# A change to a kernel

A Trainium2 kernel in Tile for eight cores. Each change is traced through the code before it is run; then its result is given, and at the end why.

## The inputs

From the reference program:

~~~python
kernel_name = 'mk_adaln_d1_jaxref_r4_600426'
_drawn_inputs = setup_float32
def setup_float32(seed: int=0):
    np.random.seed(seed)
    _w = jnp.asarray
    def _L0_attn_setup():
        import jax, jax.numpy as jnp
        import numpy as np
        D_MODEL = 256
        N_HEADS = 16
        D_HEAD = 64
        B, S = (8, 256)
        EPS = 1.1920929e-07
        key = jax.random.key(0)
        k1, k2, k3 = jax.random.split(key, 3)
        x = jax.random.normal(k1, (B, S, D_MODEL), dtype=jnp.float32)
        W_qkv = jax.random.normal(k2, (3 * N_HEADS * D_HEAD, D_MODEL), dtype=jnp.float32) * 0.02
        b_qkv = jnp.zeros((3 * N_HEADS * D_HEAD,), dtype=jnp.float32)
        W_o = jax.random.normal(k3, (D_MODEL, N_HEADS * D_HEAD), dtype=jnp.float32) * 0.02
        b_o = jnp.zeros((D_MODEL,), dtype=jnp.float32)
        return {'x': x, 'W_qkv': W_qkv, 'b_qkv': b_qkv, 'W_o': W_o, 'b_o': b_o}
    _L0_attn_in = _L0_attn_setup()
    def _L0_ffn_setup():
        import jax, jax.numpy as jnp
        import numpy as np
        B, S, D, H, E = (8, 512, 256, 1024, 16)
        key = jax.random.key(0)
        ks = jax.random.split(key, 4)
        sd = 1.0 / np.sqrt(D).astype(np.float32)
        sh = 1.0 / np.sqrt(H).astype(np.float32)
        return {'x': jax.random.normal(ks[0], (B, S, D), jnp.float32), 'Wg': jax.random.normal(ks[1], (D, E), jnp.float32) * sd, 'bg': jnp.zeros((E,), jnp.float32), 'W1': jax.random.normal(ks[2], (E, D, H), jnp.float32) * sd, 'b1': jnp.zeros((E, H), jnp.float32), 'W2': jax.random.normal(ks[3], (E, H, D), jnp.float32) * sh, 'b2': jnp.zeros((E, D), jnp.float32)}
    _L0_ffn_in = _L0_ffn_setup()
    _L0_c = _w((lambda *s: np.random.randn(*s).astype(np.float32) * 0.05)(4, 256))
    _L0_wmod = _w((lambda *s: np.random.randn(*s).astype(np.float32) * 0.05)(256, 6 * 256) * 256 ** (-0.5))
    _d = {'L0_attn_x': _L0_attn_in['x'], 'L0_attn_W_qkv': _L0_attn_in['W_qkv'], 'L0_attn_b_qkv': _L0_attn_in['b_qkv'], 'L0_attn_W_o': _L0_attn_in['W_o'], 'L0_attn_b_o': _L0_attn_in['b_o'], 'L0_ffn_Wg': _L0_ffn_in['Wg'], 'L0_ffn_bg': _L0_ffn_in['bg'], 'L0_ffn_W1': _L0_ffn_in['W1'], 'L0_ffn_b1': _L0_ffn_in['b1'], 'L0_ffn_W2': _L0_ffn_in['W2'], 'L0_ffn_b2': _L0_ffn_in['b2'], 'L0_c': _L0_c, 'L0_wmod': _L0_wmod}
    _x0 = _d['L0_attn_x']
    _d['L0_attn_x'] = jax.random.normal(jax.random.fold_in(jax.random.key(0), 1), (4, 1024, 256), dtype=_x0.dtype)
    del _x0
    return _d
def setup_float32(seed=0):
    import zlib
    import numpy as np
    out = dict(_drawn_inputs(seed))
    spreads = {'L0_attn_b_qkv': (0.0, 0.333),
     'L0_attn_b_o': (0.0, 0.296),
     'L0_ffn_bg': (0.0, 0.501),
     'L0_ffn_b1': (0.0, 0.8),
     'L0_ffn_b2': (0.0, 0.8)}
    factors = {'L0_attn_W_qkv': 4.907}
    for name, (base, spread) in spreads.items():
        noise = np.random.default_rng([zlib.crc32(name.encode()), seed]).standard_normal(out[name].shape)
        drawn = base * np.exp(spread * noise) if base else spread * noise
        out[name] = jnp.asarray(drawn.astype(out[name].dtype))
    for name, factor in factors.items():
        out[name] = (out[name] * factor).astype(out[name].dtype)
    return out
def setup_inputs():
    return {k: jnp.asarray(v).astype(jnp.bfloat16) for k, v in setup_float32(0).items()}
~~~

## The kernel

This version passes the check below.

~~~python
from contextlib import ExitStack
import ml_dtypes
import numpy as np
import concourse.bass as bass
from concourse import mybir
BF = mybir.dt.bfloat16
F32 = mybir.dt.float32
I32 = mybir.dt.int32
ALU = mybir.AluOpType
ACTF = mybir.ActivationFunctionType
AX = mybir.AxisListType
GROUPS = [list(range(8))]
BIG = -1.0e30
def input_shard_spec():
    all8 = ("core_a", "core_b", "hbm")
    return {
        "L0_attn_x": (("core_a", "core_b"), None, None),
        "L0_attn_W_qkv": ("hbm", None),
        "L0_attn_b_qkv": ("hbm",),
        "L0_ffn_W1": (all8, None, None),
        "L0_ffn_b1": (all8, None),
        "L0_ffn_W2": (all8, None, None),
        "L0_ffn_b2": (all8, None),
    }
def const_bf16():
    c = np.zeros((128, 1024), np.float32)
    k = np.arange(128)
    c[:, 0:128] = np.eye(128)
    for p in range(128):
        for half in range(2):
            r = half * 64 + (p % 64)
            c[p, 128 + half * 128 : 256 + half * 128] = k > r
            c[p, 384 + half * 128 + r] = BIG
    c[:, 640:768] = 1.0
    c[:, 768:896] = k[:, None] < k[None, :]
    c[:, 896:1024] = k[None, :]
    return c.astype(ml_dtypes.bfloat16)
CF_ID, CF_RE, CF_E, CF_R32, CF_R64, CF_BASE, CF_S, CF_R512, CF_N = 0, 128, 144, 208, 272, 336, 400, 402, 914
def const_f32():
    c = np.zeros((128, CF_N), np.float32)
    c[:, CF_ID : CF_ID + 128] = np.eye(128)
    c[:, CF_RE : CF_RE + 16] = 16 - np.arange(16)
    c[:, CF_E : CF_E + 64] = np.tile(np.arange(16) * 256.0, 4)
    c[:, CF_R32 : CF_R32 + 64] = np.tile(np.arange(32) != 0, 2)
    c[:, CF_R64 : CF_R64 + 64] = np.tile(np.arange(16) != 0, 4)
    tt = np.arange(32)
    c[:, CF_BASE : CF_BASE + 64] = np.tile(((tt % 8) * 4 + tt // 8) * 128.0, 2)
    p = np.arange(128)
    c[:, CF_S] = p
    c[:, CF_S + 1] = p + 128
    c[:, CF_R512 : CF_R512 + 512] = np.tile(np.arange(32) != 0, 16)
    return c
def kernel(tc, ins, outs):
    with ExitStack() as st:
        build(tc, ins, outs, st)
def build(tc, ins, outs, st):
    nc = tc.nc
    V, A, P, G, S = nc.vector, nc.scalar, nc.tensor, nc.gpsimd, nc.sync
    out = outs[0]
    x, Wqkv, bqkv = ins["L0_attn_x"], ins["L0_attn_W_qkv"], ins["L0_attn_b_qkv"]
    Wo, bo = ins["L0_attn_W_o"], ins["L0_attn_b_o"]
    Wg, bg = ins["L0_ffn_Wg"], ins["L0_ffn_bg"]
    W1, b1, W2, b2 = ins["L0_ffn_W1"], ins["L0_ffn_b1"], ins["L0_ffn_W2"], ins["L0_ffn_b2"]
    cin, wmod = ins["L0_c"], ins["L0_wmod"]
    cb_d = nc.inline_tensor(const_bf16())
    cf_d = nc.inline_tensor(const_f32())
    cst = st.enter_context(tc.sbuf_pool(name="cst", bufs=1))
    wk = st.enter_context(tc.sbuf_pool(name="wk", bufs=3))
    pep = st.enter_context(tc.sbuf_pool(name="pep", bufs=10))
    ps = st.enter_context(tc.psum_pool(name="ps", bufs=3))
    pz = st.enter_context(tc.psum_pool(name="pz", bufs=2))
    slots = {
        "hT": "s1", "zall": "s1", "x_sb": "s2", "x1": "s2", "y": "s3", "y2": "s3", "sq": "s4", "xg": "s4",
        "rr": "s5", "sbr": "s5", "h2f": "s5", "wm": "s6", "yT": "s6", "wq": "s7", "woT": "s7", "wT": "s8",
        "cal": "s8", "wo": "s9", "tf": "s9", "qT0": "q0", "qT1": "q1", "qT2": "q2", "qT3": "q3", "kT0": "k0",
        "kT1": "k1", "kT2": "k2", "kT3": "k3", "h2": "q0", "hs": "q1", "hg": "q2", "hgT": "q3", "ysb": "k0",
        "yg": "k1", "fo": "k2", "ct": "k3", "vv": "vv", "h1": "vv", "zT0": "z0", "pin": "z0",
    }
    def T(shape, dt, name):
        return cst.tile(shape, dt, name=name, tag=slots.get(name, name))
    def PS(shape, dt, name):
        return ps.tile(shape, dt, name=name, tag="s")
    def PZ(shape, dt, name):
        return pz.tile(shape, dt, name=name, tag="z")
    c_sb = T([4, 256], BF, "c_sb")
    A.dma_start(out=c_sb[:], in_=cin[:, :])
    x_sb = T([128, 8, 256], BF, "x_sb")
    xv = x[0].rearrange("(t p) d -> p t d", p=128)
    for q in range(4):
        S.dma_start(out=x_sb[:, 2 * q : 2 * q + 2], in_=xv[:, 2 * q : 2 * q + 2])
    cb = T([128, 1024], BF, "cb")
    A.dma_start(out=cb[:], in_=cb_d[:, :])
    wm = T([128, 2, 1536], BF, "wm")
    wmv = wmod[:, :].rearrange("(k p) n -> p k n", p=128)
    A.dma_start(out=wm[:, :, 0:512], in_=wmv[:, :, 0:512])
    wq = T([128, 3, 4, 256], BF, "wq")
    wqv = Wqkv[:, :].rearrange("(b p j) d -> j p b d", p=128, j=3)
    for j in range(3):
        S.dma_start(out=wq[:, j], in_=wqv[j])
    brow = T([1, 1536], BF, "brow")
    A.dma_start(out=brow[:], in_=bqkv[:].unsqueeze(0))
    cf = T([128, CF_N], F32, "cf")
    S.dma_start(out=cf[:], in_=cf_d[:, :])
    S.dma_start(out=wm[:, :, 512:1536], in_=wmv[:, :, 512:1536])
    wo = T([128, 2, 1024], BF, "wo")
    S.dma_start(out=wo[:], in_=Wo[:, :].rearrange("(k p) f -> p k f", p=128))
    wgb = T([128, 2, 16], BF, "wgb")
    S.dma_start(out=wgb[:], in_=Wg[:, :].rearrange("(k p) e -> p k e", p=128))
    bgb = T([128, 16], BF, "bgb")
    S.dma_start(out=bgb[:], in_=bg[:].unsqueeze(0).to_broadcast([128, 16]))
    bob = T([128, 256], BF, "bob")
    S.dma_start(out=bob[:], in_=bo[:].unsqueeze(0).to_broadcast([128, 256]))
    b1r = T([16, 128], BF, "b1r")
    S.dma_start(out=b1r[:], in_=b1[:, :].rearrange("e (m p) -> (e m) p", p=128))
    b2b = T([128, 2, 256], BF, "b2b")
    S.dma_start(out=b2b[:], in_=b2[:, :].unsqueeze(0).to_broadcast([128, 2, 256]))
    w1 = T([128, 2, 2, 1024], BF, "w1")
    w2 = T([128, 2, 8, 256], BF, "w2")
    for e in range(2):
        S.dma_start(out=w1[:, e], in_=W1[e].rearrange("(k p) h -> p k h", p=128))
        S.dma_start(out=w2[:, e], in_=W2[e].rearrange("(m p) d -> p m d", p=128))
    idb = cb[:, 0:128]
    mskA = cb[:, 128:384].rearrange("p (h k) -> p h k", h=2)
    mskB = cb[:, 384:640].rearrange("p (h k) -> p h k", h=2)
    oneb, trib, iorow = cb[:, 640:768], cb[:, 768:896], cb[:, 896:1024]
    idf = cf[:, CF_ID : CF_ID + 128]
    eps5 = T([128, 2], F32, "eps5")
    V.memset(eps5[:, 0:1], 1e-5)
    V.memset(eps5[:, 1:2], 1.1920929e-07)
    A.preload_act_table_set("natural_log_exp_and_others")
    pidv = V.partition_id()
    pc = PZ([128, 2, 4], BF, "pc")
    for k in range(2):
        P.transpose(pc[:, k], c_sb[:, k * 128 : k * 128 + 128], idb[0:4, 0:4])
    sg = T([128, 3, 8], F32, "sg")
    pcv = pc[:].rearrange("p k b -> p (k b)")
    A.activation(out=sg[:, 0], in_=pcv, func=ACTF.Exp, scale=-1.0)
    V.tensor_scalar_add(out=sg[:, 0], in0=sg[:, 0], scalar1=1.0)
    V.reciprocal(out=sg[:, 1], in_=sg[:, 0])
    V.tensor_mul(out=sg[:, 2], in0=sg[:, 1], in1=pcv)
    sT = T([128, 3, 2, 4], BF, "sT")
    sTv = sT[:].rearrange("p s k b -> p s (k b)")
    V.tensor_copy(out=sTv[:, 0], in_=sg[:, 2])
    V.tensor_sub(out=sg[:, 0], in0=sg[:, 2], in1=sTv[:, 0])
    V.tensor_copy(out=sTv[:, 1], in_=sg[:, 0])
    V.tensor_sub(out=sg[:, 1], in0=sg[:, 0], in1=sTv[:, 1])
    V.tensor_copy(out=sTv[:, 2], in_=sg[:, 1])
    modT = T([128, 12, 4], F32, "modT")
    def mod_part(c0, c1):
        pm = PZ([128, 8, 12], F32, "pm")
        for c in range(c0, c1):
            for k in range(2):
                P.matmul(
                    pm[:, c - c0], lhsT=wm[:, k, c * 128 : c * 128 + 128], rhs=sT[:, :, k],
                    start=(k == 0), stop=(k == 1),
                )
        V.tensor_reduce(
            out=modT[:, c0:c1], in_=pm[:, 0 : c1 - c0].rearrange("p c (s b) -> p c b s", s=3), axis=AX.X, op=ALU.add
        )
    mod_part(0, 4)
    mo = T([128, 4], F32, "mo")
    V.tensor_copy(out=mo[:].unsqueeze(2), in_=modT[:, 0:4, bass.ds(pidv // 2, 1)])
    V.tensor_scalar_add(out=mo[:, 2:4], in0=mo[:, 2:4], scalar1=1.0)
    bs = T([128, 8, 6], F32, "bs")
    mv = T([128, 8, 2], F32, "mv")
    rs = T([128, 8], F32, "rs")
    y = T([128, 8, 256], BF, "y")
    hT = T([128, 2, 1024], F32, "hT")
    sq = T([128, 2, 1024], BF, "sq")
    hn = T([128, 2, 1024], BF, "hn")
    rr = T([128, 1024], F32, "rr")
    for hf in range(2):
        t0 = hf * 4
        for t in range(t0, t0 + 4):
            V.bn_stats(out=bs[:, t], in_=x_sb[:, t])
            V.bn_aggr(out=mv[:, t], in_=bs[:, t])
        A.activation(out=rs[:, t0 : t0 + 4], in_=mv[:, t0 : t0 + 4, 1], func=ACTF.Ln, bias=eps5[:, 0:1])
        A.activation(out=rs[:, t0 : t0 + 4], in_=rs[:, t0 : t0 + 4], func=ACTF.Exp, scale=-0.5)
        for t in range(t0, t0 + 4):
            V.tensor_scalar(
                out=y[:, t], in0=x_sb[:, t], scalar1=mv[:, t, 0:1], scalar2=rs[:, t : t + 1],
                op0=ALU.subtract, op1=ALU.mult,
            )
        cs = slice(hf * 512, hf * 512 + 512)
        py = PS([128, 2, 4, 128], BF, "py")
        for k in range(2):
            for t in range(4):
                P.transpose(py[:, k, t], y[:, t0 + t, k * 128 : k * 128 + 128], idb)
        for k in range(2):
            src = py[:, k].rearrange("p t q -> p (t q)")
            if k == 0:
                V.tensor_scalar(
                    out=hT[:, k, cs], in0=src, scalar1=mo[:, 2 + k : 3 + k], scalar2=mo[:, k : k + 1],
                    op0=ALU.mult, op1=ALU.add,
                )
                A.activation(out=sq[:, k, cs], in_=hT[:, k, cs], func=ACTF.Square)
            else:
                A.activation(
                    out=hT[:, k, cs], in_=src, func=ACTF.Identity, scale=mo[:, 2 + k : 3 + k], bias=mo[:, k : k + 1]
                )
                G.tensor_mul(out=sq[:, k, cs], in0=hT[:, k, cs], in1=hT[:, k, cs])
        pr = PZ([128, 512], F32, "pr")
        for k in range(2):
            P.matmul(pr[:], lhsT=oneb, rhs=sq[:, k, cs], start=(k == 0), stop=(k == 1))
        A.activation(out=rr[:, cs], in_=pr[:], func=ACTF.Ln, scale=1.0 / 256, bias=eps5[:, 1:2])
        A.activation(out=rr[:, cs], in_=rr[:, cs], func=ACTF.Exp, scale=-0.5)
        for k in range(2):
            eng = V if k == 0 else G
            eng.tensor_mul(out=hn[:, k, cs], in0=hT[:, k, cs], in1=rr[:, cs])
    wT = T([128, 3, 2, 512], BF, "wT")
    def w_transpose(j):
        pw = PS([128, 2, 512], BF, "pw")
        for k in range(2):
            for b in range(4):
                P.transpose(pw[:, k, b * 128 : b * 128 + 128], wq[:, j, b, k * 128 : k * 128 + 128], idb)
        A.copy(out=wT[:, j], in_=pw[:])
    for j in range(3):
        w_transpose(j)
    pb = PS([128, 520], F32, "pb")
    bv3 = brow[:].rearrange("o (f j) -> o j f", j=3)
    P.matmul(pb[:, 0:512], lhsT=oneb[0:1, :], rhs=bv3[:, 2], start=True, stop=True)
    for j in range(2):
        for b in range(4):
            P.matmul(
                pb[:, 512 + j * 4 + b : 513 + j * 4 + b], lhsT=bv3[:, j, b * 128 : b * 128 + 128],
                rhs=oneb[0:1, 0:1], start=True, stop=True,
            )
    bvb = T([128, 520], F32, "bvb")
    V.tensor_copy(out=bvb[:], in_=pb[:])
    qT = [T([128, 1024], BF, f"qT{p}") for p in range(4)]
    kT = [T([128, 1024], BF, f"kT{p}") for p in range(4)]
    vv = T([128, 8, 512], BF, "vv")
    def proj_qk(p, j, h):
        dst = (qT, kT)[j][p]
        pq = PZ([128, 512], F32, "pq")
        for k in range(2):
            P.matmul(
                pq[:], lhsT=wT[:, j, k, p * 128 : p * 128 + 128], rhs=hn[:, k, h * 512 : h * 512 + 512],
                start=(k == 0), stop=(k == 1),
            )
        bcol = bvb[:, 512 + j * 4 + p : 513 + j * 4 + p]
        if j == 0:
            A.activation(out=dst[:, h * 512 : h * 512 + 512], in_=pq[:], func=ACTF.Identity, bias=bcol)
        else:
            V.tensor_scalar_add(out=dst[:, h * 512 : h * 512 + 512], in0=pq[:], scalar1=bcol)
    def proj_v(t):
        pv = PZ([128, 512], F32, "pv")
        for k in range(2):
            P.matmul(
                pv[:], lhsT=hn[:, k, t * 128 : t * 128 + 128], rhs=wT[:, 2, k], start=(k == 0), stop=(k == 1),
            )
        V.tensor_tensor(out=vv[:, t], in0=pv[:], in1=bvb[:, 0:512], op=ALU.add)
    zT = [T([128, 1024], BF, f"zT{p}") for p in range(4)]
    zall = T([128, 4, 8, 128], BF, "zall")
    def exchange(dst, src, pattern, kind="rearrange"):
        with tc.collective(replica_groups=GROUPS, shared_outs=[dst], sems=1) as cc:
            inc = cc.remote_dma_broadcast_einops(dst, src, remote_sem=cc.sems[0], **{kind: pattern})
            cc.wait_inc(cc.sems[0], inc, acquire=[dst])
    xo8 = T([128, 8, 256], BF, "xo8")
    exchange(xo8[:], x_sb[:], "R p S f -> S p R f")
    class Pair:
        def __init__(self, p):
            self.p = p
            self.sm = wk.tile([128, 8, 2], F32, name="sm")
            self.rc = wk.tile([128, 8, 2], F32, name="rc")
            self.vs = wk.tile([128, 8, 2, 64], BF, name="vs")
            self.pes = []
        def scores(self, i):
            p = self.p
            N = 1024 - 128 * i
            nm = wk.tile([128, 2], F32, name="nm")
            pe = pep.tile([128, 2, 1024], BF, name="pe", tag="pe")
            self.pes.append(pe)
            if i < 4:
                ap = [PS([128, 1024], F32, "st")[:, 0:N] for _ in range(2)]
            else:
                s2 = PS([128, 2, 512], F32, "st2")
                ap = [s2[:, h, 0:N] for h in range(2)]
            ks = slice(i * 128, i * 128 + 128)
            for m in range(2):
                for h in range(2):
                    hs = slice(h * 64, h * 64 + 64)
                    P.matmul(
                        ap[h][:, m * 64 : m * 64 + 64], lhsT=mskA[hs, m], rhs=mskB[hs, m, m * 64 : m * 64 + 64],
                        start=(m == 0), stop=False, skip_group_check=True,
                    )
            for c0 in range(0, N, 512):
                c1 = min(N, c0 + 512)
                for h in range(2):
                    hs = slice(h * 64, h * 64 + 64)
                    P.matmul(
                        ap[h][:, c0:c1], lhsT=kT[p][hs, ks], rhs=qT[p][hs, i * 128 + c0 : i * 128 + c1],
                        start=(c0 > 0), stop=True, skip_group_check=True,
                    )
            if i < 4:
                for h in range(2):
                    V.tensor_reduce(out=nm[:, h : h + 1], in_=ap[h], axis=AX.X, op=ALU.max, negate=True)
            else:
                V.tensor_reduce(out=nm[:], in_=s2[:, :, 0:N], axis=AX.X, op=ALU.max, negate=True)
            for h in range(2):
                A.activation(
                    out=pe[:, h, 0:N], in_=ap[h], func=ACTF.Exp, bias=nm[:, h : h + 1],
                    accum_out=self.sm[:, i, h : h + 1],
                )
        def scale_v(self, i0, i1):
            n, p = i1 - i0, self.p
            V.reciprocal(out=self.rc[:, i0:i1], in_=self.sm[:, i0:i1])
            G.tensor_mul(
                out=self.vs[:, i0:i1],
                in0=vv[:, i0:i1, p * 128 : p * 128 + 128].rearrange("p i (h d) -> p i h d", h=2),
                in1=self.rc[:, i0:i1].unsqueeze(3).to_broadcast([128, n, 2, 64]),
            )
        def pv(self, half, i0, i1):
            q0 = half * 512
            last = 3 if half == 0 else 7
            if i0 == 0:
                self.zp = PZ([128, 512], F32, "zp")
            for i in range(i0, i1):
                a = max(q0, i * 128)
                for h in range(2):
                    P.matmul(
                        self.zp[h * 64 : h * 64 + 64, a - q0 : 512], lhsT=self.vs[:, i, h],
                        rhs=self.pes[i][:, h, a - i * 128 : q0 + 512 - i * 128],
                        start=(i == 0), stop=(i == last), skip_group_check=True,
                    )
            if i1 == last + 1:
                V.tensor_copy(out=zT[self.p][:, q0 : q0 + 512], in_=self.zp[:])
        def send(self):
            p = self.p
            exchange(zall[:, p], zT[p][:].rearrange("p (s q) -> p s q", s=8), "R p S q -> S p R q")
    prev = None
    def attn(p):
        nonlocal prev
        c = Pair(p)
        c.scores(0)
        if prev is not None:
            prev.pv(1, 4, 8)
            prev.send()
        c.scores(1)
        if p == 0:
            for t in range(4):
                proj_v(t)
        if p < 3:
            for j in range(2):
                c.scores(2 + j)
                for h in range(2):
                    proj_qk(p + 1, j, h)
        else:
            c.scores(2)
            c.scores(3)
        c.scale_v(0, 4)
        c.scores(4)
        c.pv(0, 0, 4)
        c.scores(5)
        if p == 0:
            for t in range(4, 8):
                proj_v(t)
        c.scores(6)
        c.pv(1, 0, 4)
        c.scores(7)
        c.scale_v(4, 8)
        prev = c
    for j in range(2):
        for h in range(2):
            proj_qk(0, j, h)
    attn(0)
    mod_part(4, 12)
    mr = T([128, 4, 4, 2], F32, "mr")
    mt = T([128, 3, 8], F32, "mt")
    mch = lambda v: modT[:, 2 * v : 2 * v + 2, :].rearrange("p k b -> p b k")
    for slot, vsrc in ((0, 2), (3, 5)):
        m3 = mt[:].rearrange("p s (b k) -> p s b k", k=2)
        V.tensor_scalar(out=m3[:, 0], in0=mch(vsrc), scalar1=0.0, scalar2=None, op0=ALU.is_ge)
        V.tensor_scalar_max(out=m3[:, 1], in0=mch(vsrc), scalar1=0.25)
        V.tensor_scalar_min(out=m3[:, 2], in0=mch(vsrc), scalar1=-0.25)
        V.tensor_sub(out=m3[:, 1], in0=m3[:, 1], in1=m3[:, 2])
        V.tensor_mul(out=m3[:, 1], in0=m3[:, 1], in1=m3[:, 0])
        V.tensor_add(out=mr[:, slot], in0=m3[:, 1], in1=m3[:, 2])
    V.tensor_scalar_add(out=mr[:, 1], in0=mch(4), scalar1=1.0)
    V.tensor_copy(out=mr[:, 2], in_=mch(3))
    pmr = PZ([32, 128], F32, "pmr")
    P.transpose(pmr[:], mr[:].rearrange("p v b k -> p (v b k)"), idf)
    mrow = T([32, 128], F32, "mrow")
    V.tensor_copy(out=mrow[:], in_=pmr[:])
    mod_d = nc.dram_tensor("mod_d", [32, 128], F32)
    S.dma_start(out=mod_d[:, :], in_=mrow[:])
    bc = T([128, 4, 4, 256], F32, "bc")
    S.dma_start(
        out=bc[:].rearrange("p v b d -> p (v b d)"),
        in_=mod_d[:, :].rearrange("a b -> (a b)").unsqueeze(0).to_broadcast([128, 4096]),
    )
    wgf = T([128, 2, 16], F32, "wgf")
    V.tensor_copy(out=wgf[:], in_=wgb[:])
    wgm = T([128, 4, 2, 16], F32, "wgm")
    sbr = T([128, 4, 2, 128], F32, "sbr")
    G.tensor_copy(out=sbr[:], in_=mr[:, 2].unsqueeze(3).to_broadcast([128, 4, 2, 128]))
    pcs = PZ([128, 4, 16], F32, "pcs")
    for b in range(4):
        for k in range(2):
            V.tensor_scalar_mul(out=wgm[:, b, k], in0=wgf[:, k], scalar1=mr[:, 1, b, k : k + 1])
            P.matmul(pcs[:, b], lhsT=sbr[:, b, k], rhs=wgf[:, k], start=(k == 0), stop=(k == 1))
    lc = T([128, 4, 16], F32, "lc")
    V.tensor_add(out=lc[:], in0=pcs[:], in1=bgb[:].unsqueeze(1).to_broadcast([128, 4, 16]))
    woT = T([128, 8, 256], BF, "woT")
    for g in range(2):
        pw = PS([128, 4, 256], BF, "pwo")
        for c in range(4):
            for k in range(2):
                P.transpose(
                    pw[:, c, k * 128 : k * 128 + 128], wo[:, k, (g * 4 + c) * 128 : (g * 4 + c) * 128 + 128], idb
                )
        A.copy(out=woT[:, g * 4 : g * 4 + 4], in_=pw[:])
    pb1 = PZ([128, 16], BF, "pb1")
    P.transpose(pb1[:], b1r[:], idb[0:16, 0:16])
    b1T = T([128, 2, 8], F32, "b1T")
    V.tensor_copy(out=b1T[:], in_=pb1[:].rearrange("p (e m) -> p e m", e=2))
    xg = T([128, 4, 256], F32, "xg")
    G.tensor_mul(out=xg[:], in0=bc[:, 0], in1=bob[:].unsqueeze(1).to_broadcast([128, 4, 256]))
    G.tensor_add(out=xg[:], in0=xg[:], in1=xo8[:].rearrange("p (b h) f -> p b h f", h=2)[:, :, 0])
    for p in range(1, 4):
        attn(p)
    prev.pv(1, 4, 8)
    prev.send()
    pp = [PS([128, 2, 512], F32, f"pp{g}") for g in range(2)]
    for p in range(4):
        for b in range(4):
            for hh in range(2):
                P.matmul(
                    pp[b // 2][:, b % 2, 0:256], lhsT=zall[:, p, 2 * b + hh], rhs=woT[:, hh * 4 + p],
                    start=(p == 0 and hh == 0), stop=(p == 3 and hh == 1),
                )
    x1 = T([128, 4, 256], F32, "x1")
    y2 = T([128, 4, 256], F32, "y2")
    h2f = T([128, 4, 256], F32, "h2f")
    h2 = T([128, 4, 256], BF, "h2")
    bs2 = T([128, 4, 6], F32, "bs2")
    mv2 = T([128, 4, 2], F32, "mv2")
    rs2 = T([128, 4], F32, "rs2")
    yT = T([128, 4, 2, 128], F32, "yT")
    plg = PZ([128, 4, 16], F32, "plg")
    for b in range(4):
        V.tensor_mul(out=x1[:, b], in0=pp[b // 2][:, b % 2, 0:256], in1=bc[:, 0, b])
        V.tensor_add(out=x1[:, b], in0=x1[:, b], in1=xg[:, b])
        V.bn_stats(out=bs2[:, b], in_=x1[:, b])
        V.bn_aggr(out=mv2[:, b], in_=bs2[:, b])
        A.activation(out=rs2[:, b : b + 1], in_=mv2[:, b, 1:2], func=ACTF.Ln, bias=eps5[:, 0:1])
        A.activation(out=rs2[:, b : b + 1], in_=rs2[:, b : b + 1], func=ACTF.Exp, scale=-0.5)
        V.tensor_scalar(
            out=y2[:, b], in0=x1[:, b], scalar1=mv2[:, b, 0:1], scalar2=rs2[:, b : b + 1],
            op0=ALU.subtract, op1=ALU.mult,
        )
        pyt = PZ([128, 2, 128], F32, "pyt")
        for k in range(2):
            P.transpose(pyt[:, k], y2[:, b, k * 128 : k * 128 + 128], idf)
        A.copy(out=yT[:, b], in_=pyt[:])
        for k in range(2):
            P.matmul(plg[:, b], lhsT=yT[:, b, k], rhs=wgm[:, b, k], start=(k == 0), stop=(k == 1))
        G.tensor_mul(out=h2f[:, b], in0=y2[:, b], in1=bc[:, 1, b])
        G.tensor_add(out=h2[:, b], in0=h2f[:, b], in1=bc[:, 2, b])
    bc16 = lambda ap: ap.unsqueeze(2).to_broadcast([128, 4, 16])
    lg = T([128, 4, 16], F32, "lg")
    mx = T([128, 4], F32, "mx")
    k1 = T([128, 4, 16], F32, "k1")
    km = T([128, 4], F32, "km")
    oh = T([128, 4, 16], BF, "oh")
    V.tensor_add(out=lg[:], in0=plg[:], in1=lc[:])
    V.tensor_reduce(out=mx[:], in_=lg[:], axis=AX.X, op=ALU.max)
    V.tensor_tensor(out=k1[:], in0=lg[:], in1=bc16(mx[:]), op=ALU.is_equal)
    V.tensor_mul(out=k1[:], in0=k1[:], in1=cf[:, CF_RE : CF_RE + 16].unsqueeze(1).to_broadcast([128, 4, 16]))
    V.tensor_reduce(out=km[:], in_=k1[:], axis=AX.X, op=ALU.max)
    V.tensor_tensor(out=oh[:], in0=k1[:], in1=bc16(km[:]), op=ALU.is_equal)
    prk = PZ([128, 2, 64], F32, "prk")
    ohv = oh[:].rearrange("p b e -> p (b e)")
    P.matmul(prk[:, 0], lhsT=oneb, rhs=ohv, start=True, stop=True)
    P.matmul(prk[:, 1], lhsT=trib, rhs=ohv, start=True, stop=True)
    co = T([128, 2, 64], F32, "co")
    rk = T([128, 64], F32, "rk")
    V.tensor_copy(out=co[:, 0], in_=prk[:, 0])
    V.tensor_tensor_scan(
        out=co[:, 1], data0=cf[:, CF_R64 : CF_R64 + 64], data1=co[:, 0], initial=0.0, op0=ALU.mult, op1=ALU.add
    )
    V.tensor_sub(out=co[:, 1], in0=co[:, 1], in1=co[:, 0])
    cal = T([128, 8, 128], F32, "cal")
    exchange(cal[:], co[:].rearrange("p a f -> p (a f)"), "R p f -> S p R f", "repeat")
    V.tensor_add(out=rk[:], in0=prk[:, 1], in1=co[:, 1])
    V.tensor_mul(out=k1[:], in0=rk[:].rearrange("p (b e) -> p b e", b=4), in1=oh[:])
    lp = T([128, 4], F32, "lp")
    V.tensor_reduce(out=lp[:], in_=k1[:], axis=AX.X, op=ALU.add)
    perm = T([128, 4, 128], BF, "perm")
    hs = T([128, 4, 256], BF, "hs")
    pso = [PS([128, 2, 512], F32, f"pso{g}") for g in range(2)]
    for b in range(4):
        V.tensor_scalar(out=perm[:, b], in0=iorow, scalar1=lp[:, b : b + 1], scalar2=None, op0=ALU.is_equal)
        P.matmul(pso[b // 2][:, b % 2, 0:256], lhsT=perm[:, b], rhs=h2[:, b], start=True, stop=True)
        if b % 2 == 0:
            A.copy(out=hs[:, b], in_=pso[b // 2][:, b % 2, 0:256])
        else:
            V.tensor_copy(out=hs[:, b], in_=pso[b // 2][:, b % 2, 0:256])
    htab = nc.dram_tensor("htab", [4096, 256], BF)
    exchange(htab[:, :].rearrange("(r b p) f -> r b p f", r=8, b=4), hs[:], "R p b f -> S R b p f", "repeat")
    ex = T([128, 4, 16], F32, "ex")
    gate = T([128, 4], F32, "gate")
    V.tensor_sub(out=lg[:], in0=lg[:], in1=bc16(mx[:]))
    A.activation(out=ex[:], in_=lg[:], func=ACTF.Exp)
    V.tensor_reduce(out=gate[:], in_=ex[:], axis=AX.X, op=ALU.add)
    V.reciprocal(out=gate[:], in_=gate[:])
    calv = cal[:].rearrange("p r (a b e) -> p a e b r", a=2, b=4)
    c2 = T([128, 2, 2, 4, 8], F32, "c2")
    for a in range(2):
        V.tensor_copy(out=c2[:, a], in_=calv[:, a, bass.ds(pidv * 2, 2)])
    c2f = c2[:].rearrange("p a e b r -> p a (e b r)")
    p0 = T([128, 64], F32, "p0")
    dd = T([128, 64], F32, "dd")
    dl = T([128, 2, 32], F32, "dl")
    V.tensor_tensor_scan(
        out=p0[:], data0=cf[:, CF_R32 : CF_R32 + 64], data1=c2f[:, 0], initial=0.0, op0=ALU.mult, op1=ALU.add
    )
    V.tensor_sub(out=p0[:], in0=p0[:], in1=c2f[:, 0])
    V.tensor_sub(out=dd[:], in0=c2f[:, 1], in1=p0[:])
    V.tensor_add(out=dd[:], in0=dd[:], in1=cf[:, CF_BASE : CF_BASE + 64])
    ddv = dd[:].rearrange("p (e t) -> p e t", e=2)
    V.tensor_copy(out=dl[:, :, 0:1], in_=ddv[:, :, 0:1])
    V.tensor_sub(out=dl[:, :, 1:32], in0=ddv[:, :, 1:32], in1=ddv[:, :, 0:31])
    cmp = T([128, 2, 2, 32], F32, "cmp")
    b4 = [128, 2, 2, 32]
    sid = cf[:, CF_S : CF_S + 2]
    for e in range(2):
        V.tensor_tensor(
            out=cmp[:, e], in0=p0[:].rearrange("p (e t) -> p e t", e=2)[:, e].unsqueeze(1).to_broadcast([128, 2, 32]),
            in1=sid.unsqueeze(2).to_broadcast([128, 2, 32]), op=ALU.is_le,
        )
        V.tensor_mul(out=cmp[:, e], in0=cmp[:, e], in1=dl[:, e].unsqueeze(1).to_broadcast([128, 2, 32]))
    ix = T([128, 2, 2], F32, "ix")
    V.tensor_reduce(out=ix[:], in_=cmp[:], axis=AX.X, op=ALU.add)
    V.tensor_add(out=ix[:], in0=ix[:], in1=sid.unsqueeze(1).to_broadcast([128, 2, 2]))
    ixi = T([128, 4], I32, "ixi")
    V.tensor_scalar(
        out=ixi[:], in0=ix[:].rearrange("p e s -> p (e s)"), scalar1=0.0, scalar2=4095.0, op0=ALU.max, op1=ALU.min
    )
    hg = T([128, 4, 256], BF, "hg")
    for j in range(4):
        G.indirect_dma_start(
            out=hg[:, j], out_offset=None, in_=htab[:, :],
            in_offset=bass.IndirectOffsetOnAxis(ap=ixi[:, j : j + 1], axis=0),
        )
    hgT = T([128, 2, 512], BF, "hgT")
    h1 = T([128, 2, 8, 256], BF, "h1")
    ysb = T([128, 2, 2, 256], BF, "ysb")
    for e in range(2):
        pg = PS([128, 2, 256], BF, "pg")
        for sb in range(2):
            for k in range(2):
                P.transpose(pg[:, k, sb * 128 : sb * 128 + 128], hg[:, e * 2 + sb, k * 128 : k * 128 + 128], idb)
        V.tensor_copy(out=hgT[:, :, e * 256 : e * 256 + 256], in_=pg[:])
        for m4 in range(2):
            ph = PS([128, 4, 256], F32, "ph")
            for mi in range(4):
                m = m4 * 4 + mi
                for k in range(2):
                    P.matmul(
                        ph[:, mi], lhsT=w1[:, e, k, m * 128 : m * 128 + 128], rhs=hgT[:, k, e * 256 : e * 256 + 256],
                        start=(k == 0), stop=(k == 1),
                    )
                if m % 2 == 0:
                    A.activation(out=h1[:, e, m], in_=ph[:, mi], func=ACTF.Relu, bias=b1T[:, e, m : m + 1])
                else:
                    V.tensor_scalar(
                        out=h1[:, e, m], in0=ph[:, mi], scalar1=b1T[:, e, m : m + 1], scalar2=0.0,
                        op0=ALU.add, op1=ALU.max,
                    )
        py_ = PS([128, 2, 512], F32, "py_")
        for sb in range(2):
            for m in range(8):
                P.matmul(
                    py_[:, sb, 0:256], lhsT=h1[:, e, m, sb * 128 : sb * 128 + 128], rhs=w2[:, e, m],
                    start=(m == 0), stop=(m == 7),
                )
            V.tensor_add(out=ysb[:, e, sb], in0=py_[:, sb, 0:256], in1=b2b[:, e])
    ytab = nc.dram_tensor("ytab", [4096, 256], BF)
    exchange(
        ytab[:, :].rearrange("(r b p) f -> r b p f", r=8, b=4), ysb[:].rearrange("p e s f -> p (e s) f"),
        "R p b f -> S R b p f", "repeat",
    )
    ct = T([128, 16, 4, 8], F32, "ct")
    V.tensor_copy(out=ct[:], in_=calv[:, 0])
    pin = T([128, 16, 4, 8], F32, "pin")
    f3 = lambda t: t[:].rearrange("p e b r -> p (e b r)")
    V.tensor_tensor_scan(
        out=f3(pin), data0=cf[:, CF_R512 : CF_R512 + 512], data1=f3(ct), initial=0.0, op0=ALU.mult, op1=ALU.add
    )
    V.tensor_sub(out=f3(pin), in0=f3(pin), in1=f3(ct))
    ps4 = T([128, 4, 16], F32, "ps4")
    V.tensor_sub(out=rk[:], in0=rk[:], in1=co[:, 1])
    V.tensor_add(
        out=ps4[:].unsqueeze(3), in0=pin[:].rearrange("p e b r -> p b e r")[:, :, :, bass.ds(pidv, 1)],
        in1=rk[:].rearrange("p (b e) -> p b e", b=4).unsqueeze(3),
    )
    V.tensor_mul(out=ps4[:], in0=ps4[:], in1=oh[:])
    pos = T([128, 4], F32, "pos")
    eb = T([128, 4], F32, "eb")
    V.tensor_reduce(out=pos[:], in_=ps4[:], axis=AX.X, op=ALU.add)
    V.tensor_mul(out=k1[:], in0=cf[:, CF_E : CF_E + 64].rearrange("p (b e) -> p b e", b=4), in1=oh[:])
    V.tensor_reduce(out=eb[:], in_=k1[:], axis=AX.X, op=ALU.add)
    keep = T([128, 4], F32, "keep")
    V.tensor_scalar(out=keep[:], in0=pos[:], scalar1=256.0, scalar2=None, op0=ALU.is_lt)
    V.tensor_mul(out=gate[:], in0=gate[:], in1=keep[:])
    V.tensor_scalar_min(out=pos[:], in0=pos[:], scalar1=255.0)
    sli = T([128, 4], I32, "sli")
    V.tensor_add(out=sli[:], in0=pos[:], in1=eb[:])
    yg = T([128, 4, 256], BF, "yg")
    fo = T([128, 4, 256], BF, "fo")
    fin = [pep.tile([128, 8, 256], BF, name="fin", tag="pe") for b in range(4)]
    tf = T([128, 4, 256], F32, "tf")
    for b in range(4):
        G.indirect_dma_start(
            out=yg[:, b], out_offset=None, in_=ytab[:, :],
            in_offset=bass.IndirectOffsetOnAxis(ap=sli[:, b : b + 1], axis=0),
        )
    for b in range(4):
        V.scalar_tensor_tensor(
            out=tf[:, b], in0=yg[:, b], scalar=gate[:, b : b + 1], in1=bc[:, 3, b], op0=ALU.mult, op1=ALU.mult
        )
        V.tensor_add(out=fo[:, b], in0=tf[:, b], in1=x1[:, b])
    for b in range(4):
        exchange(fin[b][:], fo[:, b], "R p f -> S p R f", "repeat")
        S.dma_start(out=out[b].rearrange("(r p) d -> p r d", p=128), in_=fin[b][:])
~~~

## The check

Each version is built for the chip and then run in the instruction-level simulator with its race detector on. The run must end, and the outputs must be finite and agree with the reference within bounds. A version can fail by a data race, a semaphore race, a deadlock, NaN or inf, wrong values, a read of memory that it has not written, or a refusal by the build. The simulator fills memory that was never written with NaN and refuses most reads of bytes that still belong to an earlier tile. Tile gives a tile its slot at its first write; tiles of one tag take their slots in the order in which the code first writes them, while other ready work may be reordered; a deadlock over slots is found when the kernel is built.

## Change 1, to the kernel above

~~~diff
--- before.py
+++ after.py
@@ -265,41 +265,42 @@
             self.rc = wk.tile([128, 8, 2], F32, name="rc")
             self.vs = wk.tile([128, 8, 2, 64], BF, name="vs")
             self.pes = []
-        def scores(self, i):
+        def scores(self, i, h0=0):
             p = self.p
             N = 1024 - 128 * i
+            nh = 1 if i < 4 else 2
             nm = wk.tile([128, 2], F32, name="nm")
-            pe = pep.tile([128, 2, 1024], BF, name="pe", tag="pe")
-            self.pes.append(pe)
-            if i < 4:
-                ap = [PS([128, 1024], F32, "st")[:, 0:N] for _ in range(2)]
-            else:
-                s2 = PS([128, 2, 512], F32, "st2")
-                ap = [s2[:, h, 0:N] for h in range(2)]
+            if h0 == 0:
+                self.pes.append(pep.tile([128, 2, 1024], BF, name="pe", tag="pe"))
+            pe = self.pes[i]
+            heads = range(h0, h0 + nh)
+            st = PS([128, nh, 1024 // nh], F32, "st")
             ks = slice(i * 128, i * 128 + 128)
+            for h in heads:
+                hs = slice(h * 64, h * 64 + 64)
+                P.matmul(
+                    st[:, h - h0, 0 : min(N, 512)], lhsT=kT[p][hs, ks], rhs=qT[p][hs, i * 128 : i * 128 + min(N, 512)],
+                    start=True, stop=True, skip_group_check=True,
+                )
             for m in range(2):
-                for h in range(2):
+                for h in heads:
                     hs = slice(h * 64, h * 64 + 64)
                     P.matmul(
-                        ap[h][:, m * 64 : m * 64 + 64], lhsT=mskA[hs, m], rhs=mskB[hs, m, m * 64 : m * 64 + 64],
+                        st[:, h - h0, m * 64 : m * 64 + 64], lhsT=mskA[hs, m], rhs=mskB[hs, m, m * 64 : m * 64 + 64],
                         start=(m == 0), stop=False, skip_group_check=True,
                     )
             for c0 in range(0, N, 512):
                 c1 = min(N, c0 + 512)
-                for h in range(2):
+                for h in heads:
                     hs = slice(h * 64, h * 64 + 64)
                     P.matmul(
-                        ap[h][:, c0:c1], lhsT=kT[p][hs, ks], rhs=qT[p][hs, i * 128 + c0 : i * 128 + c1],
+                        st[:, h - h0, c0:c1], lhsT=kT[p][hs, ks], rhs=qT[p][hs, i * 128 + c0 : i * 128 + c1],
                         start=(c0 > 0), stop=True, skip_group_check=True,
                     )
-            if i < 4:
-                for h in range(2):
-                    V.tensor_reduce(out=nm[:, h : h + 1], in_=ap[h], axis=AX.X, op=ALU.max, negate=True)
-            else:
-                V.tensor_reduce(out=nm[:], in_=s2[:, :, 0:N], axis=AX.X, op=ALU.max, negate=True)
-            for h in range(2):
+            V.tensor_reduce(out=nm[:, 0:nh], in_=st[:, :, 0:N], axis=AX.X, op=ALU.max, negate=True)
+            for h in heads:
                 A.activation(
-                    out=pe[:, h, 0:N], in_=ap[h], func=ACTF.Exp, bias=nm[:, h : h + 1],
+                    out=pe[:, h, 0:N], in_=st[:, h - h0, 0:N], func=ACTF.Exp, bias=nm[:, h - h0 : h - h0 + 1],
                     accum_out=self.sm[:, i, h : h + 1],
                 )
         def scale_v(self, i0, i1):
@@ -324,7 +325,10 @@
                         start=(i == 0), stop=(i == last), skip_group_check=True,
                     )
             if i1 == last + 1:
-                V.tensor_copy(out=zT[self.p][:, q0 : q0 + 512], in_=self.zp[:])
+                if half == 0:
+                    V.tensor_copy(out=zT[self.p][:, q0 : q0 + 512], in_=self.zp[:])
+                else:
+                    A.copy(out=zT[self.p][:, q0 : q0 + 512], in_=self.zp[:])
         def send(self):
             p = self.p
             exchange(zall[:, p], zT[p][:].rearrange("p (s q) -> p s q", s=8), "R p S q -> S p R q")
@@ -332,34 +336,39 @@
     def attn(p):
         nonlocal prev
         c = Pair(p)
-        c.scores(0)
+        c.scores(0, 0)
+        c.scores(0, 1)
         if prev is not None:
             prev.pv(1, 4, 8)
             prev.send()
-        c.scores(1)
+        c.scores(1, 0)
+        c.scores(1, 1)
         if p == 0:
             for t in range(4):
                 proj_v(t)
-        if p < 3:
-            for j in range(2):
-                c.scores(2 + j)
-                for h in range(2):
-                    proj_qk(p + 1, j, h)
-        else:
-            c.scores(2)
-            c.scores(3)
-        c.scale_v(0, 4)
+        c.scale_v(0, 2)
+        for i in range(2, 4):
+            for h in range(2):
+                if p < 3:
+                    proj_qk(p + 1, i - 2, h)
+                c.scores(i, h)
+        c.scale_v(2, 4)
         c.scores(4)
-        c.pv(0, 0, 4)
+        c.pv(0, 0, 2)
         c.scores(5)
         if p == 0:
             for t in range(4, 8):
                 proj_v(t)
+        c.scale_v(4, 6)
+        c.pv(0, 2, 4)
         c.scores(6)
         c.pv(1, 0, 4)
         c.scores(7)
-        c.scale_v(4, 8)
+        c.scale_v(6, 8)
         prev = c
+    warm = PZ([128, 512], F32, "warm")
+    for _ in range(16):
+        P.matmul(warm[:], lhsT=idb, rhs=cb[:, 0:512], start=True, stop=True)
     for j in range(2):
         for h in range(2):
             proj_qk(0, j, h)
~~~

### Trace

1. The hunks.
 - `scores(self, i, h0=0)`: `nh` is 1 for i < 4 and 2 otherwise. There is one PSUM tile `st` of shape [128, nh, 1024//nh] under tag "s", and `pe` is appended only when `h0 == 0`. A score matmul with `start=True` is added ahead of the masks. The reduce, Exp and `nm` indices change.
 - `pv`: the half-1 evacuation moves from V to `A.copy`.
 - `attn`: scores are split by head for i < 4, `scale_v` becomes four calls, `pv(0, 0, 4)` becomes two calls, and the `proj_qk` order changes.
 - `warm`: a new PSUM tile under tag "z" takes 16 matmuls and has no reader.

2. PSUM size. `st` is 1024 fp32 per partition, 4 KiB or two banks, for either `nh`. Three "s" slots make six banks and two "z" slots make two more, eight in all, as before. With nh=1 one head spans both banks. With nh=2 each head has one bank. No matmul crosses a bank: the first is at most 512 columns, and the `c0` loop cuts at 512.

3. Does the added matmul leave its product in the sum, doubling the scores? Take i=0, h=0.
 - The new matmul, `start=True`, writes bank 0 columns 0:512 and sets their bits.
 - Mask m=0, `start=(m == 0)`, writes columns 0:64. The Trainium skill's PSUM page says such a matmul clears the bits over the whole 2 KiB bank in every quadrant written. The output has 128 partitions, so all four quadrants are cleared. Columns 0:64 then hold the mask, with bits set.
 - Mask m=1, start False, finds the bits of 64:128 clear and overwrites the stale scores.
 - The c0=0 matmul, start False, adds on 0:128 and overwrites on 128:512.
 The stale product is gone from every column, so the sum is mask plus scores once. The c0=512 matmul starts bank 1 for itself. For the clear to reach only 0:64, the old code would already have added onto an earlier tile's scores, because slots of tag "s" are reused with bits set. The new matmul is therefore wasted but harmless work.

4. Other trips. At i=3, N=640: the first matmul takes qT 384:896, c0=0 takes the same columns, and c0=512 takes 896:1024 into bank 1 columns 0:128. At i=7, N=128: the first matmul writes 0:128 from qT 896:1024, and there is no second chunk. At i=4, nh=2: both first matmuls go to different banks (`h - h0` = 0 and 1), each mask m=0 clears only its own bank, and N=512 gives one chunk.

5. Can two row tiles meet in one bank? Head 0 uses SBUF rows 0:64 and head 1 rows 64:128. With nh=1 a tile has a single head; with nh=2 the heads lie in separate banks. When a slot passes from a head-0 tile to a head-1 tile, the release follows the reduce and Exp of the old tile, which themselves follow its matmuls. No two row tiles share a live bank.

6. Reduce and Exp indices. For h0=1: in = `st[:, :, 0:N]` [128,1,N], out = `nm[:, 0:1]`, bias = `nm[:, 0:1]`, output `pe[:, 1, 0:N]`, sum `sm[:, i, 1]`. For nh=2 the reduce gives [128,2], and bias columns 0 and 1 match the heads. Column 1 of `nm` is unwritten when nh=1, and nothing reads it then. Each call takes a fresh `nm` out of three slots, and its last reader is the Exp of that same call.

7. `pes`. `pe = self.pes[i]`: calls run in the order (0,0), (0,1), (1,0), (1,1), (2,0), (2,1), (3,0), (3,1), 4 to 7, so the list index equals i on every trip. In pair p, `scores(0, 0)` and `scores(1, 0)` may need two slots beside the previous pair's; those ten fit `bufs=10`, and `prev.pv(1, 4, 8)` stands between them anyway. `pes[2]` onward takes slots released by finished pv calls, all earlier in the code.

8. Does each `scale_v` have its inputs?
 - (0,2) needs `sm` 0:2, both heads, and `vv` 0:2; at p=0 `proj_v` 0 to 3 precedes it.
 - (2,4) follows the loop that fills `sm` 2 and 3, and `vv` 2:4 is there.
 - (4,6) stands after scores 4 and 5 and, at p=0, after `proj_v` 4 to 7.
 - (6,8) stands after `scores(7)`.
 `pv(0, 0, 2)` reads vs 0:2; `pv(0, 2, 4)` reads vs 2:4; `pv(1, 0, 4)` reads 0:4; the next attn reads 4:8. Every slice is written earlier in the code.

9. Split pv. `if i0 == 0` makes `zp` at `pv(0, 0, 2)`, and `pv(0, 2, 4)` continues in it. i=0 starts all 512 columns in partitions 0:64 and 64:128, which are separate quadrants, so neither head clears the other. i=1 covers 128:512, i=2 256:512, i=3 384:512 with stop. The copy runs at `i1 == last + 1`, 4 == 4, so it runs once. Half 1 still runs its copy at i1=8.

10. Is there a deadlock over "z"? At p=0 `zp` holds one of two slots while four `pv` tiles of `proj_v` pass. Each needs only the other slot, freed by its V add, whose inputs `pv` and `bvb` do not depend on `zp`. If slots rotated strictly, the second of those tiles would need `zp`'s slot. But slots come from a pool of free ones: after `attn(3)`, `plg` is held across later `pyt` tiles with the same two slots, which strict rotation would block. The chain ends with `pv(0, 2, 4)` and its copy, after which `pv(1, 0, 4)` takes a slot. That tile lasts through the next pair's scores 0, which use only "s". After `attn(0)`, `mod_part`, `pmr`, `pcs` and `pb1` pass one at a time through the other slot.

11. Projections. j = i - 2 is 0 then 1, with h in 0, 1, so all four `proj_qk(p + 1, …)` calls are made before the next pair's scores. At that point `prev`'s `zp` has been copied out, so both "z" slots serve.

12. `A.copy` from PSUM fp32 to a bf16 SBUF half is legal for ScalarE, and copy sits in every table set. `send` reads the whole `zT`, so it waits for the V half and the A half; tracked dependencies order both.

13. `warm`. `lhsT=idb` [128,128] and `rhs=cb[:, 0:512]`, both loaded by the `cb` DMA, give 512 fp32 in one bank. BIG at columns 384:512 is -1e30 times 1 or 0, which is finite. All writers are TensorE in program order. With no reader the slot is released after the last matmul, and the following `pq` matmuls take slots with nothing else live. Once its last write is done, an unread tile holds nothing up.

14. Local names: `st` inside `scores` hides the ExitStack only there. `ap` and `s2` have no other use.

15. Weighing. The riskiest access is the added full-width matmul into the bank before the mask; it is closed by `start=(m == 0)` on mask m=0, which clears the bank's bits so that later writes overwrite. Next is `zp` held across `proj_v`, closed by the second free slot. No fault stands, and the forecast is a pass. What doubt remains lies with the builder's treatment of the unread `warm` tile.

Verdict before the run: it passes the check (chance of passing: 90 in 100).

### Result

The version passed the check.

## Why change 1 passed

A near version read memory that it had not written, or went out of bounds:

~~~text
concourse.bass_interp.WorkerFailure: Worker process crashed during simulation: 6 (exit code 1), 7 (exit code 1), 8 (exit code 1)
Worker 6 raised RuntimeError: Attempt to read data for sbuf tensor vv_310 (id: 44) accessed memory that's uninitialized
(The other workers' errors are in this exception's `raised`, and on stderr.)
~~~

From that version to this one:

~~~diff
--- before.py
+++ after.py
@@ -277,4 +277,10 @@
             st = PS([128, nh, 1024 // nh], F32, "st")
             ks = slice(i * 128, i * 128 + 128)
+            for h in heads:
+                hs = slice(h * 64, h * 64 + 64)
+                P.matmul(
+                    st[:, h - h0, 0 : min(N, 512)], lhsT=kT[p][hs, ks], rhs=qT[p][hs, i * 128 : i * 128 + min(N, 512)],
+                    start=True, stop=True, skip_group_check=True,
+                )
             for m in range(2):
                 for h in heads:
@@ -338,8 +344,8 @@
         c.scores(1, 0)
         c.scores(1, 1)
-        c.scale_v(0, 2)
         if p == 0:
             for t in range(4):
                 proj_v(t)
+        c.scale_v(0, 2)
         for i in range(2, 4):
             for h in range(2):
@@ -351,9 +357,9 @@
         c.pv(0, 0, 2)
         c.scores(5)
-        c.scale_v(4, 6)
-        c.pv(0, 2, 4)
         if p == 0:
             for t in range(4, 8):
                 proj_v(t)
+        c.scale_v(4, 6)
+        c.pv(0, 2, 4)
         c.scores(6)
         c.pv(1, 0, 4)
@@ -361,4 +367,7 @@
         c.scale_v(6, 8)
         prev = c
+    warm = PZ([128, 512], F32, "warm")
+    for _ in range(16):
+        P.matmul(warm[:], lhsT=idb, rhs=cb[:, 0:512], start=True, stop=True)
     for j in range(2):
         for h in range(2):
~~~

The place that could most easily have broken is the split of `scale_v` around the V projections. In pair 0, `vv` is filled only by `V.tensor_tensor(out=vv[:, t], ...)` inside `proj_v`, while `scale_v` reads `vv[:, i0:i1, ...]` in its `G.tensor_mul`. Tile orders a read only after writes that the code places before it; a write that comes later in the code gives such a read nothing to wait for. Here `for t in range(4): proj_v(t)` stands above `c.scale_v(0, 2)`, and `for t in range(4, 8)` stands above `c.scale_v(4, 6)`, so slices 0:2 and 4:6 are written first. Calls (2, 4) and (6, 8) come later still.

The near version has both calls above their loops. Its message names an uninitialized read of `vv_310`. The message names no instruction; likely it is the first such read, `scale_v(0, 2)` of pair 0. `scale_v(4, 6)` has the same fault, but that run does not show it being reached. Later pairs are safe either way, since `vv` is full by then. In the kernel before the change, `c.scale_v(0, 4)` came after the first loop, which fills slices 0:4, and `c.scale_v(4, 8)` after the second, which fills 4:8. The check counts such a read as a failure, and the message reports one.

The trace in hindsight. The forecast was right. Step 8 decided it: it placed `proj_v` 0 to 3 before (0,2) and `proj_v` 4 to 7 before (4,6), the two orders the near version lacks. Step 7 has one false statement: "`pes[2]` onward takes slots released by finished pv calls". In pair 0 its eight `pe` tiles fit in the ten slots with none released; only from pair 1 are released slots needed. Its conclusion holds. The other counts checked hold, among them eight PSUM banks, qT 384:896 at i=3, and `zp` stopping at i=3. Step 10 rests on free-slot allocation, inferred from `plg` and the `pyt` tiles. The pass settles, for the build and simulator, the doubts about `zp` held across `proj_v` and the unread `warm` tile; a chip run is not run.

To carry over. When a call that consumes a buffer is split into smaller calls and moved earlier, check for each piece, in the first trip, that the code writes its exact slice above it; later trips can hide the fault because the buffer is already full.
